# A change to a kernel

A Trainium2 kernel in raw Bass. Each change is traced through the code before it is run; then its result is given, and at the end why.

## The inputs

From the reference program:

~~~python
kernel_name = 'mk_cond_resid_d4_seqx_r8_5e7a43'
~~~

The reference program's inputs, by name, type and shape:

~~~text
x: float32 [64, 32, 512]
itok_Bx16_0_63: int32 [64, 16]
itok_B_207_1644: int32 [64]
itok_B_6_15: int32 [64]
itok_B_3_7: int32 [64]
itok_B_0_23: int32 [64]
L0_cond_Wq: float32 [4096, 512]
L0_cond_Wk: float32 [1024, 512]
L0_cond_Wv: float32 [1024, 512]
L0_cond_Wo: float32 [512, 4096]
L0_cond_q_norm_w: float32 [128]
L0_cond_k_norm_w: float32 [128]
L0_cond_k_cache: float32 [64, 32, 8, 128]
L0_cond_v_cache: float32 [64, 32, 8, 128]
L1_cond_base_weight: float32 [512, 512]
L1_cond_base_bias: float32 [512]
L1_cond_lora_A_w: float32 [32, 16, 512]
L1_cond_lora_B_w: float32 [32, 512, 16]
L2_cond_A: float32 [8, 512, 16]
L2_cond_B: float32 [8, 16, 512]
L3_cond_W: float32 [512, 512]
L3_cond_b: float32 [512]
L3_cond_lora_As: float32 [32, 512, 16]
L3_cond_lora_Bs: float32 [32, 16, 512]
~~~

## The kernel

This version passes the check below. Parts that the changes do not touch are left out, as marked.

~~~python
from contextlib import ExitStack
import numpy as np
import concourse.bass as bass
from concourse import mybir
F32 = mybir.dt.float32
F32R = mybir.dt.float32r
I32 = mybir.dt.int32
ALU = mybir.AluOpType
ACT = mybir.ActivationFunctionType
P = 128
BATCH, SEQ, HID = 64, 32, 512
D, HQ, HK = 128, 32, 8
REP = HQ // HK
PAGES, PSIZE, NPP = 64, 32, 16
CACHED = NPP * PSIZE
KEYS = CACHED + SEQ
TOKENS = BATCH * SEQ
TILES = TOKENS // P
BPT = P // SEQ
KT = HID // P
CH = 512
HPC = CH // D
V_CHUNKS = HK * D // CH
K_CHUNKS = HK * D // CH
Q_CHUNKS = HQ * D // CH
THETA, EPS = 10000.0, 1e-6
SCALE = 1.0 / float(np.sqrt(D))
MASKED = 1e30
RANK = 16
LORA_SCALE = 2.0
PI_BELOW = float(np.nextafter(np.float32(np.pi), np.float32(0)))
# ... lines 32 to 34 left out
ANGLE_STEPS = 9
TABLE_STEPS = 20
def wait(eng, sem, count):
    if isinstance(count, int) and count <= 0:
        return
    eng.wait_ge(sem, count)
def wait_all(eng, passed, *waits):
    for sem, count in waits:
        wait(eng, sem, count)
    eng.sem_inc(passed, 1)
def build_identity(eng, ident, ready):
    eng.memset(ident[:, :], 0.0).then_inc(ready, 1)
    eng.wait_ge(ready, 1)
    eng.affine_select(out=ident[:, :], in_=ident[:, :], compare_op=ALU.not_equal, fill=1.0,
                      base=0, pattern=[[-1, P]], channel_multiplier=1).then_inc(ready, 1)
def project(nc, ps, a, scratch):
    with ExitStack() as ctx:
        def sb(name, shape, dt=F32):
            return ctx.enter_context(nc.sbuf_tensor("p_" + name, shape, dt))
        def sem(name):
            return ctx.enter_context(nc.semaphore("p_" + name))
# ... lines 56 to 83 left out
        vout = sb("vout", [P, 2, CH])
        kout = sb("kout", [P, 2, BPT, HPC, SEQ])
        qout_h = sb("qout_h", [P, 2, BPT, HPC, SEQ], F32R)
        qout_l = sb("qout_l", [P, 2, BPT, HPC, SEQ], F32R)
        consts_loaded = sem("consts_loaded")
        x_loaded = sem("x_loaded")
# ... lines 90 to 114 left out
        PAIR = 2 * TILES
        V_UNITS = V_CHUNKS * TILES
        K_UNITS = K_CHUNKS * TILES
        PAIRS = (V_CHUNKS + K_CHUNKS + Q_CHUNKS) // 2
        N_ROT = (PAIRS - 1) * PAIR
        LAG = 2
        block = ctx.enter_context(nc.Block())
        def over_pairs(eng, body):
            for pair in range(3):
                body(pair, pair)
            with eng.Fori(3, PAIRS) as pair:
                body(pair, 3)
        def rot_kind(pair_kind, n):
            kind = pair_kind + (n // PAIR)
            return None if kind < 1 else "k" if kind == 1 else "q"
        @block.sync
        def _(sp):
            def load_w(chunk, par):
                wait(sp, w_lo_ready, KT * (chunk - 1))
                sp.dma_start(wraw[:, par, :, :], a["w_all"][chunk] if isinstance(chunk, int)
                             else a["w_all"][bass.ds(chunk, 1), :, :, :].rearrange("a p k n -> p (a k) n"))\
                  .then_inc(w_loaded[par], 16)
            load_w(0, 0)
            for quarter in range(4):
                wait(sp, x_lo_ready, quarter)
                sp.dma_start(xstage[:, :, :], a["xT"][:, quarter, :, :]).then_inc(x_loaded, 16)
                if quarter == 0:
                    load_w(1, 1)
            def store(pair, n, kind):
                r = PAIR * (pair - 1) + n
                par, t, c = n % 2, n % TILES, (n % PAIR) // TILES
                seqs = slice(BPT * t, BPT * t + BPT)
                if kind == "k":
                    wait(sp, k_copied, r + 1)
                    dst = scratch["k"][seqs, :, HPC * c:HPC * c + HPC, :]
                    sp.dma_start(dst.rearrange("b d h s -> d b (h s)"),
                                 kout[:, par, :, :, :].rearrange("d b h s -> d b (h s)")).then_inc(stored[par], 16)
                    return
                head = (2 * (pair - 2) + n // TILES) * HPC
                if not isinstance(head, int):
                    head = sp.snap(head)
                for name, src, done in (("qh", qout_h, q_hi_copied), ("ql", qout_l, q_lo_copied)):
                    wait(sp, done, r - K_UNITS + 1)
                    dst = scratch[name][seqs, :, bass.ds(head, HPC), :]
                    sp.dma_start(dst.rearrange("b d h s -> d b (h s)"),
                                 src[:, par, :, :, :].bitcast(F32).rearrange("d b h s -> d b (h s)"))\
                      .then_inc(stored[par], 16)
            def body(pair, kind):
                for n in range(PAIR):
                    t, c = n % TILES, n // TILES
                    if t == 0 and kind * 2 + c >= 1:
                        chunk = 2 * pair + c + 1
                        if not isinstance(pair, int):
                            chunk = sp.snap(chunk)
                        load_w(chunk, (c + 1) % 2)
                    if kind == 0:
                        wait(sp, v_copied, n + 1)
                        sp.dma_start(scratch["v"][P * t:P * t + P, CH * c:CH * c + CH], vout[:, n % 2, :])\
                          .then_inc(v_stored[n % 2], 16)
                    m = n - LAG
                    if rot_kind(kind, m):
                        store(pair, m, rot_kind(kind, m))
            over_pairs(sp, body)
            for m in range(-LAG, 0):
                store(PAIRS, m, "q")
            for par in range(2):
                sp.wait_ge(v_stored[par], 16 * V_UNITS // 2)
                sp.wait_ge(stored[par], 16 * K_UNITS // 2 + 32 * (N_ROT - K_UNITS) // 2)
            sp.wait_ge(w_loaded[0], 16 * (PAIRS + 1))
        @block.gpsimd
        def _(pool):
            pool.dma_start(pos_i[:, :], a["seqlen_by_tile"]).then_inc(consts_loaded, 16)
            pool.dma_start(row_in_seq[:, :], a["row_in_seq"]).then_inc(consts_loaded, 16)
            pool.dma_start(inv_freq[:, :], a["inv_freq"]).then_inc(consts_loaded, 16)
            pool.dma_start(norm_w[:, 0, :], a["k_norm"]).then_inc(consts_loaded, 16)
            pool.dma_start(norm_w[:, 1, :], a["q_norm"]).then_inc(consts_loaded, 16)
            build_identity(pool, ident, ident_ready)
            pool.memset(minus_half[:, :], -0.5).then_inc(pool_step, 1)
            def body(pair, kind):
                if kind == 0:
                    return
                side = 0 if kind == 1 else 1
                for n in range(PAIR):
                    r, par, t = PAIR * (pair - 1) + n, n % 2, n % TILES
                    wait(pool, proj_ready, r + 1)
                    wait(pool, rotated_ready, r - 1)
                    if kind == 1 and n == 0:
                        pool.wait_ge(table_step, TABLE_STEPS)
                    swapped = proj[:, par, :, :].rearrange("p h (a c) -> p h a c", a=2)[:, :, ::-1, :]
                    pool.tensor_tensor(by_sin[:, par, :, :].rearrange("p h (a c) -> p h a c", a=2), swapped,
                                       sin_w[:, side, t:t + 1, :].rearrange("p o (a c) -> p o a c", a=2)
                                       .to_broadcast([P, HPC, 2, D // 2]), ALU.mult).then_inc(by_sin_ready, 1)
                    pool.wait_ge(table_step, TABLE_STEPS)
                    pool.wait_ge(ss_ready, r + 1)
                    pool.tensor_scalar(mean_sq[:, par, :], ss[:, par, :], 1.0 / D, EPS, ALU.mult, ALU.add)\
                        .then_inc(pool_step, 1)
                    pool.wait_ge(pool_step, r + 2)
                    wait(pool, normed_ready, r - 1)
                    pool.tensor_tensor(rinv[:, par, :], mean_sq[:, par, :], minus_half[:, :], ALU.pow)\
                        .then_inc(rinv_ready, 1)
            over_pairs(pool, body)
        @block.scalar
        def _(act):
            def split_next(pair, n):
                t, c = n % TILES, n // TILES
                if t % 3 == 0 and 3 <= t <= 12:
                    kt, par = t // 3 - 1, (c + 1) % 2
                    act.wait_ge(w_loaded[par], 16 * (pair + 1 + c))
                    wait(act, mm_done, PAIR * pair + TILES * c)
                    act.copy(wh[:, par, kt, :], wraw[:, par, kt, :]).then_inc(w_hi_ready, 1)
            act.wait_ge(w_loaded[0], 16)
            for kt in range(KT):
                act.copy(wh[:, 0, kt, :], wraw[:, 0, kt, :]).then_inc(w_hi_ready, 1)
            for quarter in range(4):
                act.wait_ge(x_loaded, 16 * (quarter + 1))
                act.copy(xh[:, quarter, :, :], xstage[:, :, :]).then_inc(x_hi_ready, 1)
            def sines():
                act.wait_ge(table_step, ANGLE_STEPS)
                act.activation(sine[:, :, :], angle[:, :, :], ACT.Sin).then_inc(sines_ready, 1)
                act.activation(cosine, angle[:, :, :], ACT.Sin, scale=0.5).then_inc(sines_ready, 1)
            def turned_out(pair, n, kind):
                r, par = PAIR * (pair - 1) + n, n % 2
                src = ps[:, 4 + par, :].rearrange("d (h b s) -> d b h s", h=HPC, b=BPT)
                act.wait_ge(turned, r + 1)
                if kind == "k":
                    wait(act, stored[par], 16 * ((r // 2)))
                    act.copy(kout[:, par, :, :, :], src).then_inc(k_copied, 1)
                else:
                    before = 16 * (K_UNITS // 2) + 32 * (PAIR // 2) * (pair - 2) + 32 * (n // 2)
                    wait(act, stored[par], before)
                    act.copy(qout_h[:, par, :, :, :], src).then_inc(q_hi_copied, 1)
            def body(pair, kind):
                for n in range(PAIR):
                    g, par = PAIR * pair + n, n % 2
                    if kind == 0:
                        act.wait_ge(mm_done, g + 1)
                        wait(act, v_stored[par], 16 * (n // 2))
                        act.copy(vout[:, par, :], ps[:, n % 4, :]).then_inc(v_copied, 1)
                        if n == TILES - 2:
                            sines()
                    else:
                        r = PAIR * (pair - 1) + n
                        act.wait_ge(mm_done, g + 1)
                        wait(act, rotated_ready, r - 1)
                        act.copy(proj[:, par, :, :], ps[:, n % 4, :].rearrange("p (h d) -> p h d", h=HPC))\
                           .then_inc(proj_ready, 1)
                        wait(act, ss_ready, r - 1)
                        wait(act, rinv_ready, r - 1)
                        for h in range(HPC):
                            last = act.activation(square[:, par, h, :], ps[:, n % 4, D * h:D * h + D], ACT.Square,
                                                  accum_out=ss[:, par, h:h + 1])
                        last.then_inc(ss_ready, 1)
                    m = n - LAG
                    if rot_kind(kind, m):
                        turned_out(pair, m, rot_kind(kind, m))
                    split_next(pair, n)
            over_pairs(act, body)
            for m in range(-LAG, 0):
                turned_out(PAIRS, m, "q")
        @block.vector
        def _(dve):
            def split_next(pair, n):
                t, c = n % TILES, n // TILES
                if t % 3 == 0 and 3 <= t <= 12:
                    kt, par = t // 3 - 1, (c + 1) % 2
                    dve.wait_ge(w_hi_ready, KT * (2 * pair + c + 1) + kt + 1)
                    dve.tensor_tensor(wl[:, par, kt, :], wraw[:, par, kt, :], wh[:, par, kt, :].bitcast(F32),
                                      ALU.subtract).then_inc(w_lo_ready, 1)
# ... lines 283 to 291 left out
            def step(instruction):
                nonlocal done
                instruction.then_inc(table_step, 1)
                done += 1
                dve.wait_ge(table_step, done)
# ... lines 297 to 316 left out
            step(dve.tensor_scalar(norm_w[:, 1, :], norm_w[:, 1, :], -SCALE, None, ALU.mult))
            half = D // 2
            for side in range(2):
                for lo, hi in ((0, half), (half, D)):
                    w_here = norm_w[:, side, lo:hi].unsqueeze(1).to_broadcast([P, TILES, half])
                    step(dve.tensor_tensor(cos_w[:, side, :, lo:hi], cosine, w_here, ALU.mult))
                first = norm_w[:, side, 0:half].unsqueeze(1).to_broadcast([P, TILES, half])
                second = norm_w[:, side, half:D].unsqueeze(1).to_broadcast([P, TILES, half])
                step(dve.tensor_tensor(sin_w[:, side, :, half:D], sine[:, :, :], first, ALU.mult))
                step(dve.scalar_tensor_tensor(out=sin_w[:, side, :, 0:half], in0=sine[:, :, :], scalar=-1.0,
                                              in1=second, op0=ALU.mult, op1=ALU.mult))
            assert done == TABLE_STEPS, done
            def lo_out(pair, n, kind):
                if kind == "k":
                    return
                r, par = PAIR * (pair - 1) + n, n % 2
                src = ps[:, 4 + par, :].rearrange("d (h b s) -> d b h s", h=HPC, b=BPT)
                wait(dve, q_hi_copied, r - K_UNITS + 1)
                dve.tensor_tensor(qout_l[:, par, :, :, :], src, qout_h[:, par, :, :, :].bitcast(F32), ALU.subtract)\
                   .then_inc(q_lo_copied, 1)
            def body(pair, kind):
# ... lines 338 to 363 left out
        def _(pe):
            pe.wait_ge(ident_ready, 2)
            def turn(pair, n, kind):
                r, par = PAIR * (pair - 1) + n, n % 2
                pe.wait_ge(normed_ready, r + 1)
                if isinstance(r, int) and r < K_UNITS + 2:
                    wait(pe, k_copied, r - 1)
                else:
                    wait(pe, q_lo_copied, r - K_UNITS - 1)
                for h in range(HPC):
                    last = pe.transpose(ps[:, 4 + par, P * h:P * h + P], normed[:, par, h, :], ident[:, :])
                last.then_inc(turned, 1)
            def body(pair, kind):
                for n in range(PAIR):
                    g, t, c = PAIR * pair + n, n % TILES, n // TILES
                    if t == 0:
                        pe.wait_ge(w_lo_ready, KT * (2 * pair + c + 1))
                    if kind == 0 and c == 0 and t % 4 == 0:
                        pe.wait_ge(x_lo_ready, t // 4 + 1)
                    if kind == 0 or (kind == 1 and n < 4):
                        wait(pe, v_copied, g - 3)
                    else:
                        wait(pe, ss_ready, g - V_UNITS - 3)
                    cols = slice(P * (t % 4), P * (t % 4) + P)
                    for kt in range(KT):
                        for x_part, w_part in ((xh, wh), (xl, wh), (xh, wl)):
                            last = pe.matmul(ps[:, n % 4, :], x_part[:, t // 4, kt, cols], w_part[:, c, kt, :],
                                             start=(kt == 0 and x_part is xh and w_part is wh),
                                             stop=(kt == KT - 1 and w_part is wl))
                    last.then_inc(mm_done, 1)
                    m = n - LAG
                    if rot_kind(kind, m):
                        turn(pair, m, rot_kind(kind, m))
            over_pairs(pe, body)
            for m in range(-LAG, 0):
                turn(PAIRS, m, "q")
def attend(nc, ps, a, scratch):
    with ExitStack() as ctx:
        def sb(name, shape, dt=F32):
            return ctx.enter_context(nc.sbuf_tensor("a_" + name, shape, dt))
        def sem(name):
            return ctx.enter_context(nc.semaphore("a_" + name))
        RING = 4
        KEY_TILES = CACHED // P + 1
        HALF_HEADS = HK // 2
        HALF = HALF_HEADS * D
        GATHERS = KEY_TILES - 1
        V_LOADS = GATHERS + HALF_HEADS
        SLOTS = 4
        HALF_KEYS = KEYS // 2
        SETUP_STEPS = 3
        OUT_BANK = 6
        def turn_bank(n, new=False):
            return 4 + (n + n // HALF_HEADS + new) % 2
        CACHE_PARTS = 4
        kcache = sb("kcache", [P, PAGES, HK, PSIZE])
        kraw = sb("kraw", [P, 2, NPP + 1, HK, PSIZE])
        khi = sb("khi", [P, RING, KEYS], F32R)
        klo = sb("klo", [P, RING, KEYS], F32R)
        qhi = sb("qhi", [P, 2, HQ * SEQ], F32R)
        qlo = sb("qlo", [P, 2, HQ * SEQ], F32R)
        v = sb("v", [P, 2, KEY_TILES, HALF])
        key_pos = sb("key_pos", [P, KEYS])
        mask = sb("mask", [P, 2, KEYS])
        seqlen_i = sb("seqlen_i", [P, BATCH], I32)
        seqlen = sb("seqlen", [P, BATCH])
        page_of_row = sb("page_of_row", [P, BATCH * GATHERS], I32)
        half_row = sb("half_row", [P, 2])
        vrow = sb("vrow", [P, 2, BATCH * GATHERS], I32)
        vrow_now = sb("vrow_now", [P, 2, 2, GATHERS], I32)
        scores = sb("scores", [P, 2, KEYS])
        nmax = sb("nmax", [P, 2])
        probs = sb("probs", [P, SLOTS, KEYS])
        probs_new = sb("probs_new", [P, 2, HALF_HEADS, SEQ])
        sums = sb("sums", [P, 4])
        rsum = sb("rsum", [P, 4])
        probsT = sb("probsT", [P, 2, GATHERS, P])
        probsT_new = sb("probsT_new", [P, 2, P])
        oT = sb("oT", [P, 2, HK, REP * SEQ])
        ident = sb("ident", [P, P])
        consts_loaded = sem("consts_loaded")
        kcache_loaded = sem("kcache_loaded")
        kraw_loaded = [sem("kraw_loaded0"), sem("kraw_loaded1")]
        q_loaded = [sem("q_loaded0"), sem("q_loaded1")]
        v_loaded = [sem("v_loaded0"), sem("v_loaded1")]
        o_stored = [sem("o_stored0"), sem("o_stored1")]
        pool_passed = sem("pool_passed")
        dve_passed = sem("dve_passed")
        ident_ready = sem("ident_ready")
        key_pos_ready = sem("key_pos_ready")
        zeroed = sem("zeroed")
        setup_done = sem("setup_done")
        vrow_now_ready = sem("vrow_now_ready")
        mask_ready = sem("mask_ready")
        k_hi_ready = sem("k_hi_ready")
        k_lo_ready = sem("k_lo_ready")
        qk_done = sem("qk_done")
        scores_masked = sem("scores_masked")
        probs_ready = sem("probs_ready")
        probs_turned = sem("probs_turned")
        probsT_ready = sem("probsT_ready")
        new_turned = sem("new_turned")
        probsT_new_ready = sem("probsT_new_ready")
        pv_done = sem("pv_done")
        group_done = sem("group_done")
        rsum_ready = sem("rsum_ready")
        probs_scaled = sem("probs_scaled")
        new_scaled = sem("new_scaled")
        oT_ready = sem("oT_ready")
        PAIR = 2 * HK
        UNITS = BATCH * HK
        block = ctx.enter_context(nc.Block())
        def over_units(eng, step, lag):
            for n in range(PAIR):
                step(0, n)
            with eng.Fori(1, BATCH // 2) as i:
                for n in range(PAIR):
                    step(i, n)
            for n in range(lag):
                step(BATCH // 2, n)
        def there(i, n, total=UNITS):
            return not isinstance(i, int) or 0 <= PAIR * i + n < total
        @block.sync
        def _(sp):
            page = [sp.alloc_register(f"page{j}") for j in range(NPP)]
            def load_keys(b, par, source):
                sp.load(page, a["block_table"][bass.ds(b, 1), :])
                wait(sp, k_lo_ready, HK * (b - 1))
                for j in range(NPP):
                    at = sp.snap(page[j], min_val=0, max_val=PAGES - 1)
                    sp.dma_start(kraw[:, par, j, :, :], source[:, bass.ds(at, 1), :, :])\
                      .then_inc(kraw_loaded[par], 16)
                sp.dma_start(kraw[:, par, NPP, :, :], scratch["k"][bass.ds(b, 1), :, :, :]
                             .rearrange("o d h s -> d (o h) s")).then_inc(kraw_loaded[par], 16)
            def load_q(b, par):
                wait(sp, qk_done, HK * (b - 1))
                for dst, name in ((qhi, "qh"), (qlo, "ql")):
                    sp.dma_start(dst[:, par, :].bitcast(F32), scratch[name][bass.ds(b, 1), :, :, :]
                                 .rearrange("o d h s -> d (o h s)")).then_inc(q_loaded[par], 16)
            def store(b, par):
                sp.wait_ge(oT_ready, 2 * (b + 1))
                sp.dma_start(scratch["o"][bass.ds(b, 1), :, :, :].rearrange("o d h s -> d (o h s)"),
                             oT[:, par, :, :].rearrange("d h q -> d (h q)")).then_inc(o_stored[par], 16)
            def sequence(b, par):
                if not (isinstance(b, int) and b in (0, BATCH - 1)):
                    load_keys(b + 1, 1 - par, kcache)
                    load_q(b + 1, 1 - par)
                if not (isinstance(b, int) and b == 0):
                    store(b - 1, 1 - par)
            for b in range(2):
                load_keys(b, b, a["k_cacheT"])
                load_q(b, b)
            for part in range(CACHE_PARTS):
                pages = slice(PAGES // CACHE_PARTS * part, PAGES // CACHE_PARTS * (part + 1))
                sp.dma_start(kcache[:, pages, :, :], a["k_cacheT"][:, pages, :, :]).then_inc(kcache_loaded, 16)
            sp.wait_ge(kcache_loaded, 16 * CACHE_PARTS)
            sequence(0, 0)
            sequence(1, 1)
            with sp.Fori(1, BATCH // 2 - 1) as i:
                for par in range(2):
                    sequence(sp.snap(2 * i + par), par)
            sequence(BATCH - 2, 0)
            sequence(BATCH - 1, 1)
            store(BATCH - 1, 1)
            for par in range(2):
                sp.wait_ge(o_stored[par], 16 * BATCH // 2)
        @block.gpsimd
        def _(pool):
            pool.dma_start(seqlen_i[:, :], a["seqlen_all"]).then_inc(consts_loaded, 16)
            pool.dma_start(page_of_row[:, :], a["page_of_row"]).then_inc(consts_loaded, 16)
            pool.dma_start(half_row[:, :], a["half_row"]).then_inc(consts_loaded, 16)
            build_identity(pool, ident, ident_ready)
            pool.iota(key_pos[:, 0:CACHED], pattern=[[1, CACHED]], base=0, channel_multiplier=0,
                      allow_small_or_imprecise_dtypes=True).then_inc(key_pos_ready, 1)
            pool.memset(key_pos[:, CACHED:KEYS], -1.0).then_inc(key_pos_ready, 1)
            pool.wait_ge(setup_done, SETUP_STEPS)
            def gather(b, par):
                for half in range(2):
                    wait(pool, v_loaded[half], 16 * V_LOADS * (b - 1))
                pool.tensor_copy(vrow_now[:, par, :, :], vrow[:, :, bass.ds(GATHERS * b, GATHERS)])\
                    .then_inc(vrow_now_ready, 1)
                wait_all(pool, pool_passed, (vrow_now_ready, b + 1))
                for half in range(2):
                    wait_all(pool, pool_passed, (group_done, 2 * (b - 1) + half + 1))
                    for h in range(HALF_HEADS):
                        cols = slice(D * h, D * h + D)
                        pool.dma_start(v[SEQ * h:SEQ * h + SEQ, half, GATHERS, cols],
                                       scratch["v"][bass.ds(SEQ * b, SEQ), HALF * half + D * h:HALF * half + D * h + D])\
                            .then_inc(v_loaded[half], 16)
                    for j in range(GATHERS):
                        pool.indirect_dma_start(
                            v[:, half, j, :], None, a["v_rows"],
                            bass.IndirectOffsetOnAxis(ap=vrow_now[:, par, half, j:j + 1], axis=0))\
                            .then_inc(v_loaded[half], 16)
            pool.wait_ge(zeroed, 1)
            gather(0, 0)
            gather(1, 1)
            with pool.Fori(1, BATCH // 2) as i:
                for par in range(2):
                    gather(pool.snap(2 * i + par), par)
        @block.scalar
        def _(act):
            def split_high(i, n):
                u, par = PAIR * i + n, n // HK
                if n % HK == 0:
                    act.wait_ge(kraw_loaded[par], 16 * (NPP + 1) * (i + 1))
                wait(act, qk_done, u - RING + 1)
                act.copy(khi[:, n % RING, :].rearrange("d (j s) -> d j s", s=PSIZE), kraw[:, par, :, n % HK, :])\
                   .then_inc(k_hi_ready, 1)
            def exponentials(i, n):
                u, par = PAIR * i + n, n % 2
                act.wait_ge(scores_masked, u + 1)
                wait(act, probs_turned, u - SLOTS + 1)
                wait(act, new_scaled, u - SLOTS + 1)
                wait(act, rsum_ready, u - 3)
                act.activation(probs[:, n % SLOTS, :], scores[:, par, :], ACT.Exp, bias=nmax[:, par:par + 1],
                               scale=-1.0, accum_out=sums[:, n % 4:n % 4 + 1]).then_inc(probs_ready, 1)
            def turned_out(i, n):
                u, par = PAIR * i + n, n % 2
                act.wait_ge(probs_turned, u + 1)
                wait(act, pv_done, u - 1)
                act.copy(probsT[:, par, :, :].rearrange("k j q -> k (j q)"), ps[:, turn_bank(n), :])\
                   .then_inc(probsT_ready, 1)
                if n % HALF_HEADS == HALF_HEADS - 1:
                    group, g_par = (PAIR // HALF_HEADS) * i + n // HALF_HEADS, (n // HALF_HEADS) % 2
                    act.wait_ge(new_turned, group + 1)
                    wait(act, group_done, group - 1)
                    act.copy(probsT_new[:, g_par, :], ps[:, turn_bank(n, True), 0:P]).then_inc(probsT_new_ready, 1)
            def step(i, n):
                if there(i, n - 5):
                    turned_out(i, n - 5)
                if there(i, n - 3):
                    exponentials(i, n - 3)
                if there(i, n):
                    split_high(i, n)
            over_units(act, step, 5)
        @block.vector
        def _(dve):
            dve.memset(v[:, :, GATHERS, :], 0.0).then_inc(zeroed, 1)
            dve.wait_ge(consts_loaded, 48)
            dve.tensor_copy(seqlen[:, :], seqlen_i[:, :]).then_inc(setup_done, 1)
            for half in range(2):
                dve.tensor_scalar(vrow[:, half, :], page_of_row[:, :], float(2 * PSIZE), half_row[:, half:half + 1],
                                  ALU.mult, ALU.add).then_inc(setup_done, 1)
            dve.wait_ge(setup_done, SETUP_STEPS)
            dve.wait_ge(key_pos_ready, 2)
            def make_mask(i, n):
                b, par = 2 * i + n // HK, n // HK
                dve.tensor_scalar(mask[:, par, :], key_pos[:, :], seqlen[:, bass.ds(b, 1)], MASKED,
                                  ALU.is_ge, ALU.mult).then_inc(mask_ready, 1)
            def split_low(i, n):
                u, par = PAIR * i + n, (n // HK) % 2
                dve.wait_ge(k_hi_ready, u + 1)
                dve.tensor_tensor(klo[:, n % RING, :].rearrange("d (j s) -> d j s", s=PSIZE),
                                  kraw[:, par, :, n % HK, :],
                                  khi[:, n % RING, :].bitcast(F32).rearrange("d (j s) -> d j s", s=PSIZE),
                                  ALU.subtract).then_inc(k_lo_ready, 1)
            def mask_scores(i, n):
                u, par = PAIR * i + n, n % 2
                wait_all(dve, dve_passed, (qk_done, u + 1), (mask_ready, 2 * i + n // HK + 1),
                         (probs_ready, u - 1))
                dve.tensor_tensor_reduce(scores[:, par, :].rearrange("q (a k) -> q a k", a=2),
                                         ps[:, 2 * par:2 * par + 2, 0:HALF_KEYS],
                                         mask[:, (n // HK) % 2, :].rearrange("q (a k) -> q a k", a=2),
                                         1.0, 0.0 + 3e38, ALU.add, ALU.min, nmax[:, par:par + 1])\
                   .then_inc(scores_masked, 1)
            def invert_sum(i, n):
                u = PAIR * i + n
                dve.wait_ge(probs_ready, u + 1)
                dve.reciprocal(rsum[:, n % 4:n % 4 + 1], sums[:, n % 4:n % 4 + 1]).then_inc(rsum_ready, 1)
            def scale(i, n):
                u = PAIR * i + n
                dve.wait_ge(rsum_ready, u + 1)
                dve.tensor_scalar(probs[:, n % SLOTS, 0:CACHED], probs[:, n % SLOTS, 0:CACHED],
                                  rsum[:, n % 4:n % 4 + 1], None, ALU.mult).then_inc(probs_scaled, 1)
                group, place = (PAIR // HALF_HEADS) * i + n // HALF_HEADS, n % HALF_HEADS
                if place == 0:
                    wait(dve, new_turned, group - 1)
                dve.tensor_scalar(probs_new[:, (n // HALF_HEADS) % 2, place, :], probs[:, n % SLOTS, CACHED:KEYS],
                                  rsum[:, n % 4:n % 4 + 1], None, ALU.mult).then_inc(new_scaled, 1)
            def group_out(i, n):
                group, b_par = (PAIR // HALF_HEADS) * i + n // HALF_HEADS, (n // HK) % 2
                half = (n % HK) // HALF_HEADS
                if half == 0:
                    wait(dve, o_stored[b_par], 16 * (i + n // PAIR))
                dve.wait_ge(group_done, group + 1)
                dve.tensor_copy(oT[:, b_par, HALF_HEADS * half:HALF_HEADS * (half + 1), :].rearrange("d h q -> d (h q)"),
                                ps[:, OUT_BANK + half, :]).then_inc(oT_ready, 1)
            def step(i, n):
                if there(i, n) and n % HK == 0:
                    make_mask(i, n)
                if there(i, n - 4):
                    invert_sum(i, n - 4)
                if there(i, n - 3):
                    mask_scores(i, n - 3)
                if there(i, n - 4):
                    scale(i, n - 4)
                if there(i, n - 1):
                    split_low(i, n - 1)
                if there(i, n - 6) and (n - 6) % HALF_HEADS == HALF_HEADS - 1:
                    group_out(i, n - 6)
            over_units(dve, step, 6)
        @block.tensor
        def _(pe):
            pe.wait_ge(ident_ready, 2)
            def score(i, n):
                u, par, b_par, h = PAIR * i + n, n % 2, n // HK, n % HK
                if h == 0:
                    pe.wait_ge(q_loaded[b_par], 32 * (i + 1))
                pe.wait_ge(k_lo_ready, u + 1)
                wait(pe, scores_masked, u - 1)
                q_cols = slice(P * h, P * h + P)
                for part in range(2):
                    keys = slice(HALF_KEYS * part, HALF_KEYS * part + HALF_KEYS)
                    out = ps[:, 2 * par + part, 0:HALF_KEYS]
                    pe.matmul(out, qhi[:, b_par, q_cols], khi[:, n % RING, keys], start=True, stop=False)
                    pe.matmul(out, qhi[:, b_par, q_cols], klo[:, n % RING, keys], start=False, stop=False)
                    last = pe.matmul(out, qlo[:, b_par, q_cols], khi[:, n % RING, keys], start=False, stop=True)
                last.then_inc(qk_done, 1)
            def turn_probs(i, n):
                u, par = PAIR * i + n, n % 2
                pe.wait_ge(probs_scaled, u + 1)
                group, place = (PAIR // HALF_HEADS) * i + n // HALF_HEADS, n % HALF_HEADS
                if place == 1:
                    wait(pe, probsT_new_ready, group)
                else:
                    wait(pe, probsT_ready, u if place == 0 else u - 1)
                for j in range(GATHERS):
                    last = pe.transpose(ps[:, turn_bank(n), P * j:P * j + P], probs[:, n % SLOTS, P * j:P * j + P],
                                        ident[:, :])
                last.then_inc(probs_turned, 1)
                if place == HALF_HEADS - 1:
                    pe.wait_ge(new_scaled, u + 1)
                    wait(pe, probsT_ready, u)
                    pe.transpose(ps[:, turn_bank(n, True), 0:P], probs_new[:, (n // HALF_HEADS) % 2, :, :]
                                 .rearrange("q h s -> q (h s)"), ident[:, :]).then_inc(new_turned, 1)
            def weigh(i, n):
                u, par, half = PAIR * i + n, n % 2, (n % HK) // HALF_HEADS
                group, place = (PAIR // HALF_HEADS) * i + n // HALF_HEADS, n % HALF_HEADS
                if place == 0:
                    pe.wait_ge(v_loaded[half], 16 * V_LOADS * (2 * i + n // HK + 1))
                    wait(pe, oT_ready, group - 1)
                pe.wait_ge(probsT_ready, u + 1)
                for j in range(GATHERS):
                    last = pe.matmul(ps[:, OUT_BANK + half, P * place:P * place + P],
                                     v[:, half, j, D * place:D * place + D], probsT[:, par, j, :],
                                     start=(place == 0 and j == 0), stop=False)
                last.then_inc(pv_done, 1)
                if place == HALF_HEADS - 1:
                    pe.wait_ge(probsT_new_ready, group + 1)
                    for h in range(HALF_HEADS):
                        last = pe.matmul(ps[:, OUT_BANK + half, P * h:P * h + P],
                                         v[:, half, GATHERS, D * h:D * h + D], probsT_new[:, half, :],
                                         start=False, stop=(h == HALF_HEADS - 1))
                    last.then_inc(group_done, 1)
            def step(i, n):
                if there(i, n):
                    score(i, n)
                if there(i, n - 2):
                    turn_probs(i, n - 2)
                if there(i, n - 3):
                    weigh(i, n - 3)
            over_units(pe, step, 3)
def finish(nc, ps, a, scratch, out):
    with ExitStack() as ctx:
        def sb(name, shape, dt=F32):
            return ctx.enter_context(nc.sbuf_tensor("f_" + name, shape, dt))
        def sem(name):
            return ctx.enter_context(nc.semaphore("f_" + name))
        QUARTER = HQ // 8
        CHUNKS = HQ // QUARTER
        G = BPT * RANK
        STAGES = 4
        stage = sb("stage", [P, STAGES, HID])
        woh = sb("woh", [P, HQ, HID], F32R)
        wol = sb("wol", [P, HQ, HID], F32R)
        bwh = sb("bwh", [P, 2, KT, HID], F32R)
        bwl = sb("bwl", [P, 2, KT, HID], F32R)
        o_raw = sb("o_raw", [P, 2, BPT, QUARTER, SEQ])
        oh = sb("oh", [P, 2, QUARTER, P], F32R)
        ol = sb("ol", [P, 2, QUARTER, P], F32R)
        x_in = sb("x_in", [P, HID])
        x_now = sb("x_now", [P, 2, HID])
        xT = sb("xT", [P, KT, P])
        xTh = sb("xTh", [P, KT, P], F32R)
        xTl = sb("xTl", [P, KT, P], F32R)
        down = sb("down", [G, 3, HID])
        downT = sb("downT", [P, KT, G])
        up = sb("up", [P, 3, HID])
        hidden = sb("hidden", [P, P])
        own = sb("own", [G, P])
        ident = sb("ident", [P, P])
        adapter = sb("adapter", [G, 3, TILES], I32)
        rank_row = sb("rank_row", [G, 1])
        row = sb("row", [G, 3, TILES], I32)
        row_now = sb("row_now", [G, 2, 3], I32)
# ... lines 760 to 764 left out
        zeroed = sem("zeroed")
        pool_passed = sem("pool_passed")
        pe_passed = sem("pe_passed")
        ident_ready = sem("ident_ready")
# ... lines 769 to 789 left out
        PIECES = HQ + 2 * KT
        PIECES_PER_CHUNK = PIECES // CHUNKS
        def piece(p, high):
            if p < HQ:
                return (woh if high else wol)[:, p, :]
            return (bwh if high else bwl)[:, (p - HQ) // KT, p % KT, :]
        def pieces_of(t, c):
            return range(PIECES_PER_CHUNK * c, PIECES_PER_CHUNK * (c + 1)) if is_number(t, 0) else ()
        TURN_SLOT = {0: 0, 2: 1, 5: 2}
        HIDDEN_SLOT = {1: 0, 3: 1, 6: 2}
        END_SLOT = {1: 0, 4: 1, 6: 2}
        HAS_BASE = {0: 0, 2: 1}
        block = ctx.enter_context(nc.Block())
        def over_tiles(eng, tile):
            tile(0, 0)
            tile(1, 1)
            with eng.Fori(1, TILES // 2 - 1) as i:
                for par in range(2):
                    tile(eng.snap(2 * i + par), par)
            tile(TILES - 2, 0)
            tile(TILES - 1, 1)
        def is_number(t, number):
            return isinstance(t, int) and t == number
        def o_chunk(t, c):
            return scratch["o"][bass.ds(BPT * t, BPT), :, QUARTER * c:QUARTER * c + QUARTER, :]\
                .rearrange("b d h s -> d b (h s)")
        def as_loaded(buffer, par):
            return buffer[:, par, :, :, :].rearrange("d b h s -> d b (h s)")
        @block.sync
        def _(sp):
            for c in range(2):
                sp.dma_start(as_loaded(o_raw, c), o_chunk(0, c)).then_inc(o_loaded[c], 16)
            def tile(t, par):
                for c in range(CHUNKS):
                    for p in pieces_of(t, c):
                        wait(sp, w_lo_ready, p - STAGES + 1)
                        src = a["woT"][:, p, :] if p < HQ else a["baseT"][:, (p - HQ) // KT, p % KT, :]
                        sp.dma_start(stage[:, p % STAGES, :], src).then_inc(stage_loaded[p % STAGES], 16)
                    if not (is_number(t, TILES - 1) and c + 2 >= CHUNKS):
                        sp.wait_ge(o_lo_ready, CHUNKS * t + c + 1)
                        ahead = (t, c + 2) if c + 2 < CHUNKS else (t + 1, c + 2 - CHUNKS)
                        sp.dma_start(as_loaded(o_raw, c % 2), o_chunk(*ahead)).then_inc(o_loaded[c % 2], 16)
                    if c == 3:
                        wait(sp, x1_ready, t)
                        sp.dma_start(x_in[:, :], a["x"][bass.ds(P * t, P), :]).then_inc(x_loaded, 16)
                if is_number(t, 0):
                    sp.wait_ge(zeroed, 4)
                    for layer, name in ((0, "bias1"), (2, "bias3")):
                        sp.dma_start(up[G:G + 1, layer, :], a[name]).then_inc(bias_loaded, 16)
                else:
                    put(t - 1)
            def put(t):
                sp.wait_ge(x_ready, 3 * (t + 1))
                sp.dma_start(out[bass.ds(P * t, P), :], x_now[:, 1, :]).then_inc(out_stored, 16)
            over_tiles(sp, tile)
            put(TILES - 1)
            sp.wait_ge(out_stored, 16 * TILES)
        @block.gpsimd
        def _(pool):
            pool.dma_start(adapter[:, :, :], a["adapter_by_tile"]).then_inc(consts_loaded, 16)
            pool.dma_start(rank_row[:, :], a["rank_row"]).then_inc(consts_loaded, 16)
            pool.dma_start(own[:, :], a["own"]).then_inc(own_ready, 16)
            build_identity(pool, ident, ident_ready)
            pool.wait_ge(row_ready, 1)
            def gather(t, par):
                for layer in range(3):
                    wait(pool, adapters_loaded[layer], 32 * (t - 1))
                pool.tensor_copy(row_now[:, par, :], row[:, :, bass.ds(t, 1)].rearrange("g l o -> g (l o)"))\
                    .then_inc(row_now_ready, 1)
                wait_all(pool, pool_passed, (row_now_ready, t + 1))
                for layer in range(3):
                    wait_all(pool, pool_passed, (layer_done, 3 * (t - 1) + layer + 1))
                    for dst, name in ((down, "down"), (up, "up")):
                        pool.indirect_dma_start(
                            dst[0:G, layer, :], None, a[f"{name}{layer + 1}"],
                            bass.IndirectOffsetOnAxis(ap=row_now[:, par, layer:layer + 1], axis=0))\
                            .then_inc(adapters_loaded[layer], 16)
            over_tiles(pool, gather)
        @block.scalar
        def _(act):
            def split_high(t, c):
                n, par = CHUNKS * t + c, c % 2
                act.wait_ge(o_loaded[par], 16 * (CHUNKS // 2 * t + c // 2 + 1))
                wait(act, o_used, n - 1)
                act.copy(oh[:, par, :, :].rearrange("d h (b s) -> d h b s", b=BPT),
                         o_raw[:, par, :, :, :].rearrange("d b h s -> d h b s")).then_inc(o_hi_ready, 1)
            def chain(t, c):
                if c in TURN_SLOT:
                    k = 3 * t + TURN_SLOT[c]
                    turned = ps[:, 2, :].rearrange("i (k r) -> i k r", k=KT)
                    act.wait_ge(x_turned, k + 1)
                    wait(act, layer_done, k)
                    if TURN_SLOT[c] in HAS_BASE:
                        act.copy(xTh[:, :, :], turned).then_inc(xTh_ready, 1)
                    act.copy(xT[:, :, :], turned).then_inc(xT_ready, 1)
                    act.wait_ge(down_turned, k + 1)
                    act.copy(downT[:, :, :], ps[:, 3, 0:KT * G].rearrange("i (k g) -> i k g", k=KT))\
                       .then_inc(downT_ready, 1)
            def tile(t, par):
                for c in range(CHUNKS):
                    for p in pieces_of(t, c):
                        act.wait_ge(stage_loaded[p % STAGES], 16 * (p // STAGES + 1))
                        act.copy(piece(p, True), stage[:, p % STAGES, :]).then_inc(w_hi_ready, 1)
                    if c + 1 < CHUNKS:
                        split_high(t, c + 1)
                    elif not is_number(t, TILES - 1):
                        split_high(t + 1, 0)
                    if not is_number(t, 0):
                        chain(t - 1, c)
            split_high(0, 0)
            over_tiles(act, tile)
            for c in range(CHUNKS):
                chain(TILES - 1, c)
        @block.vector
        def _(dve):
# ... lines 905 to 913 left out
            def split_low(t, c):
                n, par = CHUNKS * t + c, c % 2
                dve.wait_ge(o_hi_ready, n + 1)
                dve.tensor_tensor(ol[:, par, :, :].rearrange("d h (b s) -> d h b s", b=BPT),
                                  o_raw[:, par, :, :, :].rearrange("d b h s -> d h b s"),
                                  oh[:, par, :, :].bitcast(F32).rearrange("d h (b s) -> d h b s", b=BPT),
                                  ALU.subtract).then_inc(o_lo_ready, 1)
# ... lines 921 to 946 left out
            def tile(t, par):
                for c in range(CHUNKS):
# ... lines 949 to 952 left out
                    if c + 1 < CHUNKS:
                        split_low(t, c + 1)
                    elif not is_number(t, TILES - 1):
                        split_low(t + 1, 0)
                    if not is_number(t, 0):
                        chain(t - 1, c)
                dve.wait_ge(x_loaded, 16 * (t + 1))
# ... lines 960 to 967 left out
        def _(pe):
# ... lines 969 to 982 left out
            def chain(t, c):
# ... lines 984 to 1019 left out
                if c in END_SLOT:
# ... lines 1021 to 1023 left out
                    pe.matmul(ps[:, 5 + layer, :], hidden[:, :], up[:, layer, :],
                              start=(layer not in HAS_BASE), stop=True).then_inc(layer_done, 1)
            def tile(t, par):
                for c in range(CHUNKS):
                    project_chunk(t, par, c)
                    if is_number(t, 1) and c == 0:
                        pe.wait_ge(w_lo_ready, PIECES)
                        pe.wait_ge(bias_loaded, 32)
                    if not is_number(t, 0):
                        chain(t - 1, c)
            over_tiles(pe, tile)
            for c in range(CHUNKS):
                chain(TILES - 1, c)
def build(nc, a, out):
    scratch = {
        "k": nc.dram_tensor("k_scratch", (BATCH, D, HK, SEQ), F32, kind="Internal").ap(),
        "v": nc.dram_tensor("v_scratch", (TOKENS, HK * D), F32, kind="Internal").ap(),
        "qh": nc.dram_tensor("qh_scratch", (BATCH, D, HQ, SEQ), F32, kind="Internal").ap(),
        "ql": nc.dram_tensor("ql_scratch", (BATCH, D, HQ, SEQ), F32, kind="Internal").ap(),
        "o": nc.dram_tensor("o_scratch", (BATCH, D, HQ, SEQ), F32, kind="Internal").ap(),
    }
    with nc.psum_tensor("banks", [P, 8, 512], F32) as ps:
        project(nc, ps, a, scratch)
        attend(nc, ps, a, scratch)
        finish(nc, ps, a, scratch, out)
def lay_out(x, itok_Bx16_0_63, itok_B_207_1644, itok_B_6_15, itok_B_3_7, itok_B_0_23, L0_cond_Wq, L0_cond_Wk,
            L0_cond_Wv, L0_cond_Wo, L0_cond_q_norm_w, L0_cond_k_norm_w, L0_cond_k_cache, L0_cond_v_cache,
            L1_cond_base_weight, L1_cond_base_bias, L1_cond_lora_A_w, L1_cond_lora_B_w, L2_cond_A, L2_cond_B,
            L3_cond_W, L3_cond_b, L3_cond_lora_As, L3_cond_lora_Bs):
    def by_k(w):
        return w.T.reshape(KT, P, -1).transpose(1, 0, 2)
    w_all = np.concatenate([L0_cond_Wv, L0_cond_Wk, L0_cond_Wq, L0_cond_Wv[:CH]])
    tile_of = np.arange(P) // SEQ
    flat_x = x.reshape(TOKENS, HID)
    seqlen = itok_B_207_1644
    adapters = np.stack([itok_B_6_15, itok_B_3_7, itok_B_0_23])
    return {
# ... lines 1061 to 1064 left out
        "seqlen_all": np.broadcast_to(seqlen, (P, BATCH)),
        "row_in_seq": (np.arange(P) % SEQ).astype(np.float32).reshape(P, 1),
        "inv_freq": np.broadcast_to(
            (np.float32(1) / np.float32(THETA) ** (np.arange(0, D, 2, dtype=np.float32) / np.float32(D)))
# ... lines 1069 to 1071 left out
        "k_cacheT": L0_cond_k_cache.transpose(3, 0, 2, 1),
        "v_rows": L0_cond_v_cache.reshape(PAGES * PSIZE * 2, HK * D // 2),
        "block_table": itok_Bx16_0_63,
        "page_of_row": itok_Bx16_0_63.reshape(BATCH, CACHED // P, BPT)[:, :, tile_of].transpose(2, 0, 1)
# ... lines 1076 to 1088 left out
        "rank_row": (np.arange(BPT * RANK) % RANK).astype(np.float32).reshape(-1, 1),
        "own": (np.arange(BPT * RANK)[:, None] // RANK == np.arange(P)[None, :] // SEQ).astype(np.float32),
    }
def kernel(**inputs):
# ... lines 1093 to 1096 left out
    for name, value in lay_out(**{k: np.asarray(v) for k, v in inputs.items()}).items():
        arrays[f"in_{name}"] = value = np.ascontiguousarray(value)
        aps[name] = nc.dram_tensor(f"in_{name}", value.shape, mybir.dt.from_np(value.dtype),
                                   kind="ExternalInput").ap()
    out = nc.dram_tensor("out_x", (TOKENS, HID), F32, kind="ExternalOutput").ap()
    build(nc, aps, out)
    result = run_bass_kernel_spmd(nc, [arrays], core_ids=[0])
    return result.results[0]["out_x"].reshape(BATCH, SEQ, HID)
~~~

## The check

Each version is built for the chip and then run in the instruction-level simulator with its race detector on. The run must end, and the outputs must be finite and agree with the reference within bounds. A version can fail by a data race, a semaphore race, a deadlock, NaN or inf, wrong values, a read of memory that it has not written, or a refusal by the build. The simulator fills memory that was never written with NaN and refuses most reads of bytes that still belong to an earlier tile.

## Change 1, to the kernel above

~~~diff
--- before.py
+++ after.py
@@ -408,7 +408,7 @@
         HALF_HEADS = HK // 2
         HALF = HALF_HEADS * D
         GATHERS = KEY_TILES - 1
-        V_LOADS = GATHERS + HALF_HEADS
+        HALVES = HK // HALF_HEADS
         SLOTS = 4
         HALF_KEYS = KEYS // 2
         SETUP_STEPS = 3
@@ -423,6 +423,7 @@
         qhi = sb("qhi", [P, 2, HQ * SEQ], F32R)
         qlo = sb("qlo", [P, 2, HQ * SEQ], F32R)
         v = sb("v", [P, 2, KEY_TILES, HALF])
+        v_new = sb("v_new", [P, 2, HALVES, D])
         key_pos = sb("key_pos", [P, KEYS])
         mask = sb("mask", [P, 2, KEYS])
         seqlen_i = sb("seqlen_i", [P, BATCH], I32)
@@ -446,6 +447,8 @@
         kraw_loaded = [sem("kraw_loaded0"), sem("kraw_loaded1")]
         q_loaded = [sem("q_loaded0"), sem("q_loaded1")]
         v_loaded = [sem("v_loaded0"), sem("v_loaded1")]
+        v_new_loaded = [sem("v_new_loaded0"), sem("v_new_loaded1")]
+        v_new_placed = [sem("v_new_placed0"), sem("v_new_placed1")]
         o_stored = [sem("o_stored0"), sem("o_stored1")]
         pool_passed = sem("pool_passed")
         dve_passed = sem("dve_passed")
@@ -500,6 +503,13 @@
                 for dst, name in ((qhi, "qh"), (qlo, "ql")):
                     sp.dma_start(dst[:, par, :].bitcast(F32), scratch[name][bass.ds(b, 1), :, :, :]
                                  .rearrange("o d h s -> d (o h s)")).then_inc(q_loaded[par], 16)
+            def load_new_v(b, par):
+                for half in range(HALVES):
+                    wait(sp, v_new_placed[half], HALF_HEADS * (b - 1))
+                for half in range(HALVES):
+                    src = scratch["v"][bass.ds(SEQ * b, SEQ), HALF * half:HALF * half + HALF]
+                    sp.dma_start(v_new[:, par, half, :], src.rearrange("s (h d) -> h s d", h=HALF_HEADS))\
+                      .then_inc(v_new_loaded[par], 16)
             def store(b, par):
                 sp.wait_ge(oT_ready, 2 * (b + 1))
                 sp.dma_start(scratch["o"][bass.ds(b, 1), :, :, :].rearrange("o d h s -> d (o h s)"),
@@ -508,11 +518,13 @@
                 if not (isinstance(b, int) and b in (0, BATCH - 1)):
                     load_keys(b + 1, 1 - par, kcache)
                     load_q(b + 1, 1 - par)
+                    load_new_v(b + 1, 1 - par)
                 if not (isinstance(b, int) and b == 0):
                     store(b - 1, 1 - par)
             for b in range(2):
                 load_keys(b, b, a["k_cacheT"])
                 load_q(b, b)
+                load_new_v(b, b)
             for part in range(CACHE_PARTS):
                 pages = slice(PAGES // CACHE_PARTS * part, PAGES // CACHE_PARTS * (part + 1))
                 sp.dma_start(kcache[:, pages, :, :], a["k_cacheT"][:, pages, :, :]).then_inc(kcache_loaded, 16)
@@ -537,19 +549,23 @@
                       allow_small_or_imprecise_dtypes=True).then_inc(key_pos_ready, 1)
             pool.memset(key_pos[:, CACHED:KEYS], -1.0).then_inc(key_pos_ready, 1)
             pool.wait_ge(setup_done, SETUP_STEPS)
-            def gather(b, par):
+            def gather(i, par):
+                b = 2 * i + par
+                if not isinstance(b, int):
+                    b = pool.snap(b)
                 for half in range(2):
-                    wait(pool, v_loaded[half], 16 * V_LOADS * (b - 1))
+                    wait(pool, v_loaded[half], 16 * GATHERS * (b - 1))
                 pool.tensor_copy(vrow_now[:, par, :, :], vrow[:, :, bass.ds(GATHERS * b, GATHERS)])\
                     .then_inc(vrow_now_ready, 1)
                 wait_all(pool, pool_passed, (vrow_now_ready, b + 1))
                 for half in range(2):
                     wait_all(pool, pool_passed, (group_done, 2 * (b - 1) + half + 1))
+                    wait_all(pool, pool_passed, (v_new_loaded[par], 16 * HALVES * (i + 1)),
+                             (v_loaded[1 - half], 16 * GATHERS * (b + half)))
                     for h in range(HALF_HEADS):
-                        cols = slice(D * h, D * h + D)
-                        pool.dma_start(v[SEQ * h:SEQ * h + SEQ, half, GATHERS, cols],
-                                       scratch["v"][bass.ds(SEQ * b, SEQ), HALF * half + D * h:HALF * half + D * h + D])\
-                            .then_inc(v_loaded[half], 16)
+                        rows, cols = slice(SEQ * h, SEQ * h + SEQ), slice(D * h, D * h + D)
+                        pool.tensor_copy(v[rows, half, GATHERS, cols], v_new[rows, par, half, :])\
+                            .then_inc(v_new_placed[half], 1)
                     for j in range(GATHERS):
                         pool.indirect_dma_start(
                             v[:, half, j, :], None, a["v_rows"],
@@ -557,10 +573,10 @@
                             .then_inc(v_loaded[half], 16)
             pool.wait_ge(zeroed, 1)
             gather(0, 0)
-            gather(1, 1)
+            gather(0, 1)
             with pool.Fori(1, BATCH // 2) as i:
                 for par in range(2):
-                    gather(pool.snap(2 * i + par), par)
+                    gather(i, par)
         @block.scalar
         def _(act):
             def split_high(i, n):
@@ -701,7 +717,7 @@
                 u, par, half = PAIR * i + n, n % 2, (n % HK) // HALF_HEADS
                 group, place = (PAIR // HALF_HEADS) * i + n // HALF_HEADS, n % HALF_HEADS
                 if place == 0:
-                    pe.wait_ge(v_loaded[half], 16 * V_LOADS * (2 * i + n // HK + 1))
+                    pe.wait_ge(v_loaded[half], 16 * GATHERS * (2 * i + n // HK + 1))
                     wait(pe, oT_ready, group - 1)
                 pe.wait_ge(probsT_ready, u + 1)
                 for j in range(GATHERS):
@@ -710,6 +726,7 @@
                                      start=(place == 0 and j == 0), stop=False)
                 last.then_inc(pv_done, 1)
                 if place == HALF_HEADS - 1:
+                    pe.wait_ge(v_new_placed[half], HALF_HEADS * (2 * i + n // HK + 1))
                     pe.wait_ge(probsT_new_ready, group + 1)
                     for h in range(HALF_HEADS):
                         last = pe.matmul(ps[:, OUT_BANK + half, P * h:P * h + P],
~~~

### Trace

1. The diff, in order.
   - Constants: `V_LOADS` goes; `HALVES = HK // HALF_HEADS` = 2 comes.
   - SBUF: new `v_new` `[P, 2, 2, 128]`, fp32.
   - Semaphores: new `v_new_loaded[0..1]` (by sequence parity) and `v_new_placed[0..1]` (by half).
   - Sync: new `load_new_v`, called in `sequence` and in the two-trip prologue.
   - Pool: `gather(i, par)` forms b itself. Its `v_loaded` counts use `GATHERS`, one `wait_all` with two waits is added, and four DMAs per half become four `tensor_copy` with increments of `v_new_placed[half]`.
   - The calls become `gather(0, 1)` and `gather(i, par)`.
   - Tensor engine: `weigh` waits with `GATHERS`, plus a new wait on `v_new_placed[half]` before the group's last matmuls.

2. Names and constants. `attend` is printed in full. `V_LOADS` stood in its own definition, in `gather` and in `weigh`; all three are changed. `HALVES` is defined before `v_new` uses it. KEY_TILES = 512/128 + 1 = 5, GATHERS = 4, HALF_HEADS = 4, HALF = 512.

3. Space. `v_new` adds 2·2·128·4 = 2048 bytes per partition. The large buffers (`kcache` 65536, `kraw` 34816, `khi`+`klo` 17408, `qhi`+`qlo` 16384, `v` 20480, `probs` 8704, `oT` 8192 and the rest) come to about 192.8 kB, so the new total is about 194.8 kB. The Trainium skill's SBUF page gives about 208 KiB usable, 212992 bytes, so roughly 18 kB is left.

4. The new load. `src = scratch["v"][bass.ds(SEQ * b, SEQ), HALF * half:HALF * half + HALF]` is 32 × 512, and `"s (h d) -> h s d"` makes it [4, 32, 128] with steps (128, 1024, 1). The destination `v_new[:, par, half, :]` is [128, 128]. Does the pairing land where it should? Element (h, s, d) is number 4096h + 128s + d, which is partition 32h + s, column d. Each side holds 16384 elements. The dimensions are split differently on the two sides, and h and s cannot merge into one step in DRAM. Whether the builder takes such an unequal split is not visible in printed code: loads such as `"o d h s -> d (o h s)"` bring both sides to one shape. The SBUF side steps partitions only through dim 0, and the split lies on the DRAM side, which the skill's DMA page names as a place for such blocking. Both innermost runs are 512 contiguous bytes. The access is legal as far as shown; a small doubt about a shape test remains.

5. Who wrote the DRAM bytes? The first block stores `scratch["v"]`, and its sync stream ends with `sp.wait_ge(v_stored[par], 16 * V_UNITS // 2)`. The source is filled before `attend` starts.

6. Parity count on `v_new_loaded[par]`. Each sequence adds 2·16 = 32 on its parity. The pool wait is `(v_new_loaded[par], 16 * HALVES * (i + 1))`. For b=0, i=0 it is 32 on semaphore 0; for b=1, 32 on semaphore 1; for b=33, i=16, 17·32 = 544, after loads 1, 3, ..., 33, which are 17 loads; for b=63, i=31, 1024, after 32 loads. Can a later load's increments fill an earlier wait? Load b+2 is issued only after `wait(sp, v_new_placed[half], HALF_HEADS * (b - 1))` with its own index, giving 4·(b+1): every placement of b. Those placements follow the pool's wait on load b, so only one sequence per parity is in flight.

7. Reuse of `v_new`. For load 2 both halves must reach 4, and sequence 0 placed four copies in each half. For load 63 both must reach 248 = 4·62, meaning sequence 61 is placed. Both waits precede both DMAs, so the slot being overwritten has been read. Loads 0 and 1 see counts -4 and 0, which `wait` skips, and no earlier reader exists.

8. Are all 64 sequences loaded? The prologue loads 0 and 1; `sequence(0, 0)` loads none; `sequence(1, 1)` loads 2; the Fori runs b = 2..61 and loads 3..62; `sequence(62, 0)` loads 63; `sequence(63, 1)` loads none. The set is complete, with parity `1 - par` matching b+1.

9. The copies. `v[rows, half, GATHERS, cols]` takes `v_new[rows, par, half, :]` with rows 32h..32h+31 and cols 128h..128h+127. Both sides are [32, 128] fp32 in SBUF, on the same partitions, starting at 0/32/64/96. GpSimd has no PSUM operand here. Head h's values sit in diagonal block h as before. Off-diagonal zeros come from the vector engine's memset, and `pool.wait_ge(zeroed, 1)` stands before every gather.

10. Does a Pool core read another core's bytes? Each copy reads bytes a DMA wrote, after the full count, and writes its own partitions. No copy reads another copy's output, so the skill's warning about consecutive Pool instructions does not apply.

11. Overwriting `v` slot GATHERS while TensorE still reads it. The copies follow `(group_done, 2 * (b - 1) + half + 1)`. For b=1, half 0 this is 1 (group 0, sequence 0 half 0); for b=1, half 1 it is 2. `group_done` is incremented by the last new-token matmul, the final reader of that half. The reader for sequence b is covered too: `pe.wait_ge(v_new_placed[half], HALF_HEADS * (2 * i + n // HK + 1))` gives 4 for b=0, 8 for b=1 and 256 for b=63, the count after b's fourth copy. The next sequence's copies cannot add to it early, since they need the same group finished.

12. Counts on `v_loaded[half]`. Four gathers give 64 per sequence. `weigh` waits for 64·(b+1), and the pool's opening wait is 64·(b-1), the completion of b-2, before `vrow_now[par]` is rewritten. Could b-1's gathers help meet it while b-2's still run? Those of b-1 were issued only after `group_done` covered b-2's same half, and that group's `weigh` had waited for 64·(b-1). Nothing mixes.

13. The added wait `(v_loaded[1 - half], 16 * GATHERS * (b + half))`. Half 0 at b asks half 1 for 64·b, the gathers of b-1; at b=0 it is 0 and skipped. Half 1 at b asks half 0 for 64·(b+1), the gathers issued just above in the same trip. Values: b=0 half 1, 64; b=1 half 0, 64; b=63 half 1, 4096. All were issued earlier in the pool's own stream and need nothing after the wait. It only costs overlap.

14. Can the cycle sync, pool, TensorE close? In `sequence(b)`, `load_new_v(b+1)` waits for placements of b-1. Its half 1 needs the groups of b-2, whose keys, queries and new values were loaded by `sequence(b-3)` or before. TensorE runs scores three units ahead, which reaches into b-1; `sequence(b-2)` loaded that. Group 2(b-2)+1 waits for `oT_ready` 2(b-2), outputs through b-3; their copies need stores of b-5, and before this load the stores run through b-2. No edge leads to something behind the blocked load. At b=1 the wait is for 4, which needs only sequence 0's half 1 placed, and its `group_done` count is 0.

15. Expressions. `b = pool.snap(2 * i + par)` is made inside `gather` for Fori trips; for `gather(0, 0)` and `gather(0, 1)` it stays an int, and negative counts are skipped. `i + 1` and `b + half` have the form of existing counts such as `16 * (NPP + 1) * (i + 1)`. Inside the load, `SEQ * b` takes b+1 from the sync engine's own snapped value. Tail DMAs are consumed: the loads of 62 and 63 are awaited by pool before their copies.

16. Forecast. The riskiest access is the copy into `v[rows, half, GATHERS, cols]`, closed before by `group_done` and after by the `v_new_placed[half]` wait; the reuse of `v_new` is closed by the waits in `load_new_v`. The only residue is the unequal dimension split of the new DMA, a possible build refusal that no printed line shows. A pass is the likeliest result.

Verdict before the run: it passes the check (chance of passing: 82 in 100).

### Result

The version failed with a data race.

~~~text
RaceCondition: Serialization hazard (Pool instruction with Q7 core 0 reading SBUF partitions 32-47 then Pool instruction with Q7 core 2 reading SBUF partitions 32-47): the earlier instruction is Pool instruction #503 and engine Pool is only synchronized with Pool instructions through #501 when the current instruction issues; two Q7 cores both reading, or both writing, the same 16 SBUF partitions at the same time can corrupt data and hang the Pool engine (seen on trn2 hardware). Make the Pool engine wait for the earlier instruction's completion before it issues the current one.
Earlier instruction:
I-7940 :  PL TensorCopy out=[dt.float32@a_v_set+166016:[[5120, 32], [1, 128]]] in=[dt.float32@a_v_new_set+16384:[[512, 32], [1, 128]]]  update:S[a_v_new_placed0]++1
Current instruction:
I-7945 :  PL DMACopy out=[dt.float32@a_v_set:[[5120, 128], [1, 512]]] in=[dt.float32@in_v_rows_set:[[512, 4096], [1, 512]], dt.int32@a_vrow_now_set:[[16, 128], [1, 1]], R[Pool_last_index_7943]] queue=qPoolDynamic mode=Copy oob_is_err=True cce_op=AluOpType.bypass single_packet=False ant_dge_precooked=False  update:S[a_v_loaded0]+=16
~~~

## Trying a fix

Instruction #503, I-7940, is the `pool.tensor_copy` for h=1, half 0, par 0: input offset 16384 is 32 rows of 512. Its operand starts at partition 32, so Q7 core 0 reads partitions 32-47. I-7945 is the gather for half 0, j=0; its index `vrow_now` starts at partition 0, so core 2 reads 32-47. The Pool waits before the copies give synchronization only through #501. The new copies increment `v_new_placed[half]`, but only sync and TensorE wait for it, so the gather may overlap the copy. Replacing DMAs with these copies set this off; step 10 considered only stale data. The `v_loaded[1 - half]` wait covers gather-then-copy. Pool needs copy completion between copies and gathers, which also covers the next `vrow_now` copy.

~~~diff
--- before.py
+++ after.py
@@ -567,4 +567,5 @@
                         pool.tensor_copy(v[rows, half, GATHERS, cols], v_new[rows, par, half, :])\
                             .then_inc(v_new_placed[half], 1)
+                    wait_all(pool, pool_passed, (v_new_placed[half], HALF_HEADS * (b + 1)))
                     for j in range(GATHERS):
                         pool.indirect_dma_start(
~~~

Four copies per half and sequence make the count 4 at b=0 and 256 at b=63, all issued just before the wait. Every copy then finishes before any gather, and the existing `v_loaded` waits cover the reverse order. The four copies use disjoint partitions, so need no waits among themselves. Completion depends on nothing later, so no deadlock appears. The remaining risk is a second fault hidden behind this early race, but the counts make a pass likely. Chance of passing: 88 in 100.

The patched version passed the check.

The pass confirms that the added wait closes the reported hazard and that no second fault stood behind it in this check; the patched version was not run on a chip. The patch cures the fault: all four copies of a half complete before that half's gathers. It gives up the overlap of those copies with the gathers and keeps everything the change set out to do. No other printed place needs mending.

## Why change 1 failed

The rule comes from the message: two Q7 cores may not both read, or both write, the same 16 SBUF partitions at once. In a Pool compute instruction the cores count from the operand's start partition. Before the change the new values came by `pool.dma_start`, and the start-0 `vrow_now` copy was awaited. A chip is at risk too: the message says the hazard was seen on trn2 hardware.

The trace in hindsight. The forecast of the change was wrong, and step 16's claim that the DMA's dimension split was "the only residue" is false. Step 10 failed. It closed with "No copy reads another copy's output, so the skill's warning about consecutive Pool instructions does not apply", assuming that only a read of another core's write matters and comparing copies only with copies. The neighbour after the copies, `bass.IndirectOffsetOnAxis(ap=vrow_now[:, par, half, j:j + 1], axis=0)`, was not examined.

The last sentence of step 13 is also false: it says of the added wait on `v_loaded[1 - half]` "It only costs overlap". That wait orders the other half's gathers before the next shifted copies, the opposite direction of the same hazard; a guard on one side was the clue.

Step 4's doubt about the DMA's shapes is settled for this check, since the build accepted it. The counts of steps 6, 7 and 12 hold, and the patched version passed with them unchanged.

To carry over. When Pool instructions have operands that start at different partitions, check that a completion wait separates any two in which different Q7 cores touch the same 16 partitions, whichever comes first, even when both only read.
